# A change to a kernel

A Trainium2 kernel in raw Bass. Each change is traced through the code before it is run; then its result is given, and at the end why.

## The inputs

From the reference program:

~~~python
kernel_name = 'mk_seq_preln_d1_jaxref_r4_0d9228'
~~~

The reference program's inputs, by name, type and shape:

~~~text
L0_attn_x: float32 [2, 2048, 256]
L0_attn_Wq: float32 [256, 256]
L0_attn_bq: float32 [256]
L0_attn_Wk: float32 [256, 256]
L0_attn_bk: float32 [256]
L0_attn_Wv: float32 [256, 256]
L0_attn_bv: float32 [256]
L0_attn_Wo: float32 [256, 256]
L0_attn_bo: float32 [256]
L0_attn_nrope_freq: float32 [1]
L0_ffn_gate_w: float32 [8, 256]
L0_ffn_w_up: float32 [8, 768, 256]
L0_ffn_w_down: float32 [8, 256, 384]
L0_ffn_sg_gate: float32 [384, 256]
L0_ffn_sg_up: float32 [384, 256]
L0_ffn_sg_down: float32 [256, 384]
~~~

## The kernel

This version passes the check below. Parts that the changes do not touch are left out, as marked.

~~~python
import concourse.bass as bass
from concourse import mybir
from contextlib import ExitStack
import numpy as np
def add_ffn_kernel(nc, x, wq, bq, wk, bk, wv, bv, wo, bo, freq, gate_t, experts, out):
    F32, F16, I32, U32 = mybir.dt.float32, mybir.dt.float16, mybir.dt.int32, mybir.dt.uint32
    ALU, ACT, AX = mybir.AluOpType, mybir.ActivationFunctionType, mybir.AxisListType
    ds = bass.ds
    P = 128
    N, D = x.shape
    B, H, HD = 2, 4, 64
    T = N // B
    NT, TB = N // P, T // P
    KD = D // P
    QB = 512
    NQ = T // QB
    NK = T // P
    HP = H // 2
    NBLK = B * NQ * HP
    RH = HD // 4
# ... lines 21 to 27 stand in the diff
    UPW = KD * 2 * FF
    DNW = 3 * D
    EARLY = 6
# ... lines 31 to 37 stand in the diff
    ROT = 2.0 * np.pi / (T - 1)
    ctx = ExitStack()
    with ctx:
        def sb(name, shape, dt):
            return ctx.enter_context(nc.sbuf_tensor(name, shape, dt))
        def sem(name):
            return ctx.enter_context(nc.semaphore(name))
        UP16 = EARLY * UPW * 2
        QK16 = H * T
        wide = sb("wide", [P, UP16 + 4 * QK16 + 2 * TB * D], F16)
        UPC, DNC = NE * UPW * 2, NE * DNW * 2
        w_up = wide[:, 0:UPC]
        w_dn = wide[:, UPC:UPC + DNC]
        xrow = wide[:, UPC + DNC:UPC + DNC + NT * ROW].rearrange("p (t n) -> p t n", t=NT)
        xs = xrow[:, :, 2:ROW]
        K1 = wide[:, UP16:UP16 + QK16].rearrange("p (h t) -> p h t", h=H)
        K2 = wide[:, UP16 + QK16:UP16 + 2 * QK16].rearrange("p (h t) -> p h t", h=H)
        Q1 = wide[:, UP16 + 2 * QK16:UP16 + 3 * QK16].rearrange("p (h t) -> p h t", h=H)
        Q2 = wide[:, UP16 + 3 * QK16:UP16 + 4 * QK16].rearrange("p (h t) -> p h t", h=H)
        V = wide[:, UP16 + 4 * QK16:].bitcast(F32).rearrange("p (t d) -> p t d", t=TB)
        xres = sb("xres", [P, NT, D], F32)
# ... lines 59 to 66 left out
        wqkv = sb("wqkv", [P, 2, KD, 3 * D], F16)
# ... lines 68 to 70 left out
        cos = sb("cos", [P, TB, RH], F32)
        sin = sb("sin", [P, TB, RH], F32)
# ... lines 73 to 85 left out
        ang = stage[:, 0, 0:TB * RH].rearrange("p (t j) -> p t j", t=TB)
        empty_ids = stage[:, 1, 0:SLOT_TILES * MT // P].bitcast(U32)
        wst = ring[:, 0:KD * 3 * D].rearrange("p (k n) -> p k n", k=KD)
# ... lines 89 to 98 left out
        zt = sb("zt", [P, ROW], F16)
# ... lines 100 to 106 left out
        wts = sb("wts", [P, 2, NT], F32)
        exid = sb("exid", [P, SLOT_TILES], I32)
        slots = nc.dram_tensor("slots", (SLOT_TILES * MT, ROW), F16, kind="Internal").ap()
        ytok = nc.dram_tensor("ytok", (2 * N + SLOT_TILES * MT, D), F32, kind="Internal").ap()
# ... lines 111 to 119 left out
        qlps = half(6)[0:HD, 512:1024].rearrange("p (h c) -> p h c", h=H)
        kps = half(7)[:, 0:512].rearrange("p (h c) -> p h c", h=H)
        mtps = half(7).rearrange("p (h c) -> p h c", h=2)
        pvps = banks[6]
        def upc(m, part):
# ... lines 125 to 131 stand in the diff
        ra_ready = sem("ra_ready"); rope_done = sem("rope_done")
        hi_done = sem("hi_done"); qlo_done = sem("qlo_done"); tr_q = sem("tr_q"); tr_k = sem("tr_k")
        q_stored = sem("q_stored"); k_stored = sem("k_stored")
        a_ready = sem("a_ready"); max_done = sem("max_done"); m8_done = sem("m8_done")
        negm = sem("negm"); mT_ready = sem("mT_ready"); mrow = sem("mrow")
        s_ready = sem("s_ready"); exp_done = sem("exp_done"); pv_done = sem("pv_done")
        pacc = sem("pacc"); dacc = sem("dacc"); accp_free = sem("accp_free")
        den_ready = sem("den_ready"); recip_done = sem("recip_done"); pv_copied = sem("pv_copied")
        ot_ready = sem("ot_ready"); wo_ready = sem("wo_ready"); wo_added = sem("wo_added")
        bo_added = sem("bo_added"); st_in = [sem(f"st_in{s}") for s in range(2)]; wh_done = sem("wh_done"); wl_done = sem("wl_done")
        z_out = sem("z_out"); e_out = sem("e_out"); done = sem("done"); g_in = sem("g_in")
        st2 = sem("st2"); rs2 = sem("rs2"); xn2_ready = sem("xn2_ready"); hi2 = sem("hi2"); lo2 = sem("lo2")
        t2_ready = sem("t2_ready"); xf_ready = sem("xf_ready"); lg_ready = sem("lg_ready"); top_v = sem("top_v")
        top_i = sem("top_i"); lg_kept = sem("lg_kept"); rch = sem("rch"); cnt_in = sem("cnt_in"); cnt = sem("cnt"); ew = sem("ew")
        placed = sem("placed"); routed = sem("routed"); w2_in = [sem(f"w2_in{s}") for s in range(4)]; w2h = sem("w2h"); w2l = sem("w2l")
# ... lines 147 to 153 stand in the diff
            return not (isinstance(k, int) and k < 2)
        def schedule(e, b, *stages):
            def tick(k):
                for ahead, stage_ in stages:
                    if 0 <= k + ahead < TB:
# ... lines 159 to 167 left out
        def row_sums(dve, t):
            nc.vector.bn_stats(stats[:, ds(t, 1), :].rearrange("p a n -> p (a n)"),
                               xres[:, ds(t, 1), :].rearrange("p a d -> p (a d)")).then_inc(sums_done, 1)
        def moments(dve, t, c):
            st, mu, va = stats[:, ds(t, TB), :], mean[:, ds(t, TB)], var[:, :]
            dve.wait_ge(sums_done, c * TB + TB)
            nc.vector.tensor_tensor(dm[:, :], st[:, :, 1], st[:, :, 4], ALU.subtract).then_inc(mom, 1)
            nc.vector.tensor_tensor(mu, st[:, :, 1], st[:, :, 4], ALU.add).then_inc(mom, 1)
            nc.vector.tensor_tensor(va, st[:, :, 2], st[:, :, 5], ALU.add).then_inc(mom, 1)
            dve.wait_ge(mom, c * 7 + 3)
            nc.vector.tensor_tensor(dm[:, :], dm[:, :], dm[:, :], ALU.mult).then_inc(mom, 1)
            nc.vector.tensor_scalar(mu, mu, 0.5, None, ALU.mult).then_inc(mom, 1)
            dve.wait_ge(mom, c * 7 + 5)
            nc.vector.scalar_tensor_tensor(out=va, in0=dm[:, :], scalar=D / 4.0, in1=va,
                                           op0=ALU.mult, op1=ALU.add).then_inc(mom, 1)
            dve.wait_ge(mom, c * 7 + 6)
            nc.vector.tensor_scalar(va, va, 1.0 / D, EPS, ALU.mult, ALU.add).then_inc(mom, 1)
        def moments_root(act, c):
            act.wait_ge(mom, c * 7 + 7)
            nc.scalar.activation(var[:, :], var[:, :], ACT.Sqrt).then_inc(root, 1)
        def moments_end(dve, t, c):
            dve.wait_ge(root, c * 3 + 1)
            nc.vector.reciprocal(var[:, :], var[:, :]).then_inc(root, 1)
            dve.wait_ge(root, c * 3 + 2)
            nc.vector.tensor_copy(rstd[:, ds(t, TB)], var[:, :]).then_inc(root, 1)
            dve.wait_ge(root, c * 3 + 3)
# ... lines 194 to 203 left out
                block(n + q * 2 + 1, b, q, 1, (q + 1, 0), False, m)
                block(n + q * 2 + 2, b, q + 1, 0, (q + 1, 1), True, m + 1)
            block(n + 2 * NQ - 1, b, NQ - 1, 1, None, False, None)
            last(n, b)
        block_ = nc.Block()
# ... lines 209 to 219 stand in the diff
            zrows = slots.rearrange("(c n p) d -> c p n d", p=P, n=13)
            for c in range(SLOT_TILES * MT // P // 13):
                sp.dma_start(zrows[c], zt[:, :].unsqueeze(1).broadcast_to([P, 13, ROW])).then_inc(z_out, 16)
            sp.wait_ge(z_out, 16 * 6)
            sp.dma_start(slots[:, 0:2].rearrange("(c p) n -> p c n", p=P),
                         empty_ids.bitcast(F16).rearrange("p (c n) -> p c n", n=2)).then_inc(e_out, 16)
            for i in range(2):
                if i == 0:
                    sp.wait_ge(dch, 8)
                else:
                    sp.wait_ge(e_out, 16)
                sp.dma_start(stage[:, i, :], experts[:, i * CH:(i + 1) * CH]).then_inc(st_in[i], 16)
            with sp.Fori(0, EARLY - 1) as i:
                for j in range(2):
                    sp.wait_ge(wl_done, i * 2 + j + 1)
                    sp.dma_start(stage[:, j, :], experts[:, ds((i * 2 + j + 2) * CH, CH)]).then_inc(st_in[j], 16)
        @block_.gpsimd
        def _(pool):
# ... lines 238 to 256 left out
            pool.iota(empty_ids, pattern=[[P, SLOT_TILES * MT // P]], base=2 * N, channel_multiplier=1).then_inc(pset, 1)
# ... lines 258 to 261 left out
            pool.iota(iot[:, SLOT_TILES:SLOT_TILES + 16], pattern=[[MT, 16]], base=0, channel_multiplier=0,
# ... lines 263 to 271 left out
            def rope(b, k, s):
                g = b * TB + k
                X = qk[s].rearrange("p (h c j) -> p h c j", h=2 * H, c=4)[:, :, 2:4, :]
                cb = cos[:, ds(k, 1), :].unsqueeze(2).broadcast_to([P, 2 * H, 2, RH])
                sbb = sin[:, ds(k, 1), :].unsqueeze(2).broadcast_to([P, 2 * H, 2, RH])
                pool.wait_ge(qk_ready, g + 1)
                pool.wait_ge(rope_done, (g) * 2 + AHEAD)
                pool.tensor_tensor(ra, X, cb, ALU.mult).then_inc(ra_ready, 1)
                pool.tensor_tensor(rb, X, sbb, ALU.mult).then_inc(ra_ready, 1)
# ... lines 281 to 283 left out
            def prologue(n, b):
                pool.wait_ge(xn_ready, b * TB + TB)
                bo4 = bo_sb[:, :].unsqueeze(1).broadcast_to([P, 4, D])
                for c in range(4):
                    xs = xres[:, ds(b * TB + 4 * c, 4), :]
                    pool.tensor_tensor(xs, xs, bo4, ALU.add).then_inc(bo_added, 1)
            def block(n, b, q, hp, nxt, add, m):
                pool.wait_ge(accp_free, n + 1)
                for j in range(1, 13):
                    pool.wait_ge(exp_done, n * NK + j + 1)
                    if j == 1:
                        pool.tensor_tensor(accp[:, :, :], Pr[:, 0, :, :], Pr[:, 1, :, :], ALU.add).then_inc(pacc, 1)
# ... lines 296 to 302 stand in the diff
                schedule(pool, b, (PROJ, rope))
                blocks(pool, b, prologue, block, lambda n, b: None)
        @block_.scalar
        def _(act):
# ... lines 307 to 311 left out
                              v.rearrange("(a n) -> a n", a=1).broadcast_to([P, D])).then_inc(b_in, 16)
            act.dma_start(bo_sb[:, :], bo.rearrange("(a n) -> a n", a=1).broadcast_to([P, D])).then_inc(b_in, 16)
            act.wait_ge(f_in, 16)
            nc.scalar.activation(sm[:, 1:2], sm[:, 0:1], ACT.Exp, scale=-1.0).then_inc(aset, 1)
            act.wait_ge(dch, 3)
# ... lines 317 to 329 stand in the diff
                if reused(k):
                    act.wait_ge(xtp_ready, g - 1)
                nc.scalar.activation(xh[s][:, 0, :], xn[s], ACT.Copy).then_inc(xhi_ready, 1)
            def s1b(b, k, s):
                g = b * TB + k
# ... lines 335 to 337 left out
                nc.scalar.activation(xT[s], xtp[s], ACT.Copy).then_inc(xt_ready, 1)
            def s3(b, k, s):
# ... lines 340 to 343 left out
                nc.scalar.activation(qtok[s].rearrange("p h (a c) -> p h a c", a=2),
                                     qv.unsqueeze(2).broadcast_to([P, H, 2, HD]), ACT.Copy).then_inc(hi_done, 1)
                nc.scalar.activation(ktok[s][:, :, 0:HD], kv, ACT.Copy).then_inc(hi_done, 1)
            def s3b(b, k, s):
                g = b * TB + k
                act.wait_ge(tr_q, g + 1)
                nc.scalar.activation(Q1[:, :, ds(k * P, P)], q1ps, ACT.Copy).then_inc(q_stored, 1)
                nc.scalar.activation(Q2[0:HD, :, ds(k * P, P)], qlps, ACT.Copy).then_inc(q_stored, 1)
            def none(*a):
                pass
            def block(n, b, q, hp, nxt, add, m):
                for kt in range(NK):
# ... lines 356 to 364 left out
                    nc.scalar.activation(Pr[:, kt % 4, :, :], spair(kt % 2), ACT.Exp, scale=HD ** -0.5).then_inc(exp_done, 1)
                    if kt == 5 and m is not None:
                        act.wait_ge(st_in[1 - hp], b * ((NQ - 1) * 16) + (q + (hp == 1)) * 16)
                        nc.scalar.activation(upc(m, 0), stage[:, 1 - hp, :], ACT.Copy, scale=XS_).then_inc(wh_done, 1)
                act.wait_ge(pv_done, n + 1)
                act.wait_ge(ot_ready, n + AHEAD)
                nc.scalar.activation(pvraw[:, :], pvps, ACT.Copy).then_inc(pv_copied, 1)
            with act.Fori(0, B) as b:
                schedule(act, b, (SPLIT, s1), (TURNX, s1b), (SPLITQK, s3), (STORE, s3b))
                blocks(act, b, none, block, lambda n, b: moments_root(act, b + 1))
# ... lines 375 to 382 stand in the diff
            link(nc.vector.tensor_scalar(sm[:, 2:3], sm[:, 1:2], 1.0, None, ALU.add))
            link(nc.vector.reciprocal(sm[:, 3:4], sm[:, 2:3]))
            link(nc.vector.tensor_scalar(sm[:, 4:5], sm[:, 3:4], SDT, MINB, ALU.mult, ALU.add))
# ... lines 386 to 407 stand in the diff
                                           op0=ALU.mult, op1=ALU.subtract).then_inc(ln_ready, 1)
            dve.wait_ge(ln_ready, 1)
            dve.wait_ge(b_in, 64)
            nc.vector.sem_inc(dacc, 3)
            for ahead in (ot_ready, recip_done, k_stored, wo_added):
                dve.sem_inc(ahead, AHEAD)
            def s1(b, k, s):
# ... lines 415 to 417 left out
                nc.vector.tensor_scalar(xn[s], xres[:, ds(g, 1), :].rearrange("p a d -> p (a d)"),
                                        mean[:, ds(g, 1)], rstd[:, ds(g, 1)], ALU.subtract, ALU.mult).then_inc(xn_ready, 1)
# ... lines 420 to 423 left out
            def s2(b, k, s):
# ... lines 425 to 428 left out
                nc.vector.scalar_tensor_tensor(out=qk[s], in0=banks[2 * s], scalar=1.0 / WS, in1=bias[:, 0:2 * D],
                                               op0=ALU.mult, op1=ALU.add).then_inc(qk_ready, 1)
                nc.vector.scalar_tensor_tensor(out=V[:, ds(k, 1), :].rearrange("p a d -> p (a d)"),
                                               in0=banks[2 * s + 1][:, 0:D], scalar=1.0 / WS,
                                               in1=bias[:, 2 * D:3 * D], op0=ALU.mult, op1=ALU.add).then_inc(v_ready, 1)
# ... lines 434 to 448 left out
            def max_col(n):
# ... lines 450 to 452 left out
                nc.vector.tensor_scalar(mt[:, :, HD:HD + 1], m8[:, :].unsqueeze(2), -1.0, None, ALU.mult).then_inc(negm, 1)
# ... lines 454 to 459 left out
            def normed(n, hp):
                dve.wait_ge(recip_done, n * 4 + AHEAD)
                dve.wait_ge(pv_copied, n + AHEAD)
                nc.vector.tensor_tensor(OT[:, hp, :], pvraw[:, :], recip[:, :], ALU.mult).then_inc(ot_ready, 1)
            def add_out(b, q, r):
                dve.wait_ge(wo_ready, (b * NQ + q) * 2 + r + 1)
                xs = xres[:, ds(b * TB + q * 4 + 2 * r, 2), :]
# ... lines 467 to 472 left out
            def block(n, b, q, hp, nxt, add, m):
                for kt in range(NK):
# ... lines 475 to 486 left out
                    if hp and 8 <= kt < 12:
                        if kt == 8:
                            dve.wait_ge(x_in[1], 32)
                            dve.wait_ge(wo_added, b * (2 * NQ) + AHEAD)
                        row_sums(dve, b * -TB + (q * 4 + (TB + kt - 8)))
# ... lines 492 to 495 left out
                    if kt == 12 and m is not None:
                        dve.wait_ge(wh_done, m + 1)
                        nc.vector.scalar_tensor_tensor(out=upc(m, 1), in0=stage[:, 1 - hp, :], scalar=XS_, in1=upc(m, 0),
                                                       op0=ALU.mult, op1=ALU.subtract).then_inc(wl_done, 1)
# ... lines 500 to 521 left out
        def _(pe):
# ... lines 523 to 601 left out
            def block(n, b, q, hp, nxt, add, m):
                for kt in range(NK):
                    rows = rows_of(kt) if nxt else []
# ... lines 605 to 716 left out
        def _(sp):
            def piece(i, j):
                o = i * (2 * CH) + (2 * EARLY + j) * CH if j < 2 else i * (2 * DNW) + source(j - 2)
                sp.dma_start(st_w[j], experts[:, ds(o, CH)]).then_inc(w2_in[j], 16)
            for j in range(4):
                piece(0, j)
            with sp.Fori(0, LATE // 2 - 1) as i:
                for j in range(4):
                    sp.wait_ge(w2l, i * 4 + (j + 1))
                    piece(i + 1, j)
            for j in range(NE - LATE):
                sp.wait_ge(w2l, 2 * LATE - 4 + j + 1)
                sp.dma_start(st_w[j], experts[:, source(LATE + j):source(LATE + j + 1)]).then_inc(w2_in[j], 16)
# ... lines 730 to 737 left out
        def _(act):
            act.sem_inc(xf_ready, 4)
            def high(t, s):
                act.wait_ge(xn2_ready, t + 1)
                nc.scalar.activation(xs[:, ds(t, 1), 0:D], xn2[s].unsqueeze(1), ACT.Copy).then_inc(hi2, 1)
            def columns(t, s):
                act.wait_ge(t2_ready, t + 1)
                act.wait_ge(lg_ready, t + 1)
                nc.scalar.activation(xf[s], banks[s][:, 0:D].rearrange("p (k c) -> p k c", k=KD), ACT.Copy).then_inc(xf_ready, 1)
            def weights(i, j):
                act.wait_ge(w2_in[j], i * 16 + 16)
                if j < 2:
                    nc.scalar.activation(late(i * 2 + j, 0), st_w[j], ACT.Copy, scale=XS_).then_inc(w2h, 1)
                else:
                    nc.scalar.activation(dnc(i * 2 + (j - 2), 0), st_w[j].rearrange("p (k d) -> p k d", k=3), ACT.Copy,
                                         scale=XS_).then_inc(w2h, 1)
            def rest():
                for j in range(NE - LATE):
                    act.wait_ge(w2_in[j], 16 * (LATE // 2 + 1))
                    nc.scalar.activation(dnc(LATE + j, 0), st_w[j].rearrange("p (k d) -> p k d", k=3), ACT.Copy,
                                         scale=XS_).then_inc(w2h, 1)
            flow(act, [(3, high), (2, columns)], weights=weights, middle=lambda: moments_root(act, 3), rest=rest)
# ... lines 760 to 776 left out
        def _(dve):
            def norm(t, s):
# ... lines 779 to 781 left out
                nc.vector.tensor_scalar(xn2[s], xres[:, ds(t, 1), :].rearrange("p a d -> p (a d)"),
                                        mean[:, ds(t, 1)], rstd[:, ds(t, 1)], ALU.subtract, ALU.mult).then_inc(xn2_ready, 1)
            def split(dst_low, dst_high, src, c):
                dve.wait_ge(w2h, c)
                nc.vector.scalar_tensor_tensor(out=dst_low, in0=src, scalar=XS_, in1=dst_high,
                                               op0=ALU.mult, op1=ALU.subtract).then_inc(w2l, 1)
# ... lines 788 to 793 left out
            def middle():
                moments(dve, TB, 3)
                moments_end(dve, TB, 3)
            def rest():
                for j in range(NE - LATE):
# ... lines 799 to 801 left out
            flow(dve, [(4, norm)], early=lambda t: row_sums(dve, t + TB), weights=weights, middle=middle, rest=rest)
# ... lines 803 to 805 left out
        XT = [part(0, s, 512).bitcast(F16).rearrange("p (a c t) -> p a c t", a=2, c=KD) for s in range(2)]
        SG = [part(1024, s, MT) for s in range(2)]
        HF = [part(1536, s, MT) for s in range(2)]
        HH = [part(2048, s, 384).bitcast(F16).rearrange("p (f t) -> p f t", f=3) for s in range(2)]
        HL = [part(2816, s, 384).bitcast(F16).rearrange("p (f t) -> p f t", f=3) for s in range(2)]
# ... lines 811 to 820 stand in the diff
                up(*at(i, j), (lambda: load(*at(i + 1, j + 1))) if more else None,
                   (lambda: (down(*at(i - 1, j - 1)), evac(*at(i - 1, j - 1)))) if before else None)
# ... lines 823 to 839 stand in the diff
        nothing = lambda *a: None
        moe = nc.Block()
        moe.__enter__()
        @moe.sync
        def _(sp):
            for h in range(2):
                sp.wait_ge(scat[h], 16 * 2 * (NT // 2))
            for j in range(2):
                sp.dma_start(xr[j], slots[j * MT:(j + 1) * MT, :].rearrange("(u p) n -> p u n", p=P)).then_inc(xr_in[j], 16)
            def rows_in(i, j):
                sp.wait_ge(ids_kept, i * 2 + (j + 1))
                sp.dma_start(xr[j], slots[ds((i * 2 + j + 2) * MT, MT), :].rearrange("(u p) n -> p u n", p=P)).then_inc(xr_in[j], 16)
# ... lines 852 to 869 stand in the diff
            pool.wait_ge(e_out, 16)
            ids_of = wide[:, UPC + DNC:UPC + DNC + NT * ROW].bitcast(U32).rearrange("p (t n) -> p t n", t=NT)[:, :, 0]
            TH = NT // 2
            for k in range(2):
                for h in range(2):
                    if k:
                        pool.wait_ge(scat[h], 16 * TH)
                    pool.iota(ids_of[:, h * TH:(h + 1) * TH], pattern=[[2 * P, TH]], base=h * TH * 2 * P + k,
                              channel_multiplier=2).then_inc(ids_set, 1)
                    pool.wait_ge(ids_set, 2 * k + h + 1)
# ... lines 880 to 884 left out
            def keep_ids(t, s, loads):
                pool.wait_ge(xtT, t + (S1 + 1))
                pool.wait_ge(xr_in[s], loads)
                if not (isinstance(t, int) and t < 2):
                    pool.wait_ge(ids_moved, t - 1)
                pool.tensor_tensor(kept[:, s, :].unsqueeze(2), xr[s][:, :, 0:2].bitcast(U32),
                                   zt[:, 0:4].bitcast(U32).unsqueeze(2), ALU.add).then_inc(ids_kept, 1)
            def move_ids(t, s, stores):
                pool.wait_ge(ids_kept, t + 1)
                if not (isinstance(t, int) and t < 1):
                    pool.wait_ge(y_read, t + S1)
                if stores is not None:
                    pool.wait_ge(y_out[s], stores)
                pool.tensor_tensor(ids[:, s, :], kept[:, s, :], zt[:, 0:4].bitcast(U32), ALU.add).then_inc(ids_moved, 1)
            def products_out(s):
                for u in range(2):
                    pool.indirect_dma_start(out=ytok, out_offset=bass.IndirectOffsetOnAxis(ap=ids[:, s, u:u + 1], axis=0),
                                            in_=ys[s][:, u, :], in_offset=None).then_inc(y_out[s], 16)
            keep_ids(0, 0, 16), keep_ids(1, 1, 16), move_ids(0, 0, None)
            keep_ids(2, 0, 32), move_ids(1, 1, None), products_out(0)
            with pool.Fori(0, RT // 2 - 1) as i:
# ... lines 906 to 908 left out
            move_ids(RT - 1, 0, 32 * (RT // 2)), products_out(1)
            pool.wait_ge(y_read, S1 + RT)
            pool.wait_ge(ids_moved, RT)
            products_out(0)
        @moe.scalar
        def _(act):
            def make(shared):
                def load(t, s, c):
                    act.wait_ge(xtT, c + 1)
                    nc.scalar.activation(XT[s], half(4 + s).rearrange("p (a c t) -> p a c t", a=2, c=KD), ACT.Copy).then_inc(xte, 1)
                def up(t, s, c, mid, late_):
                    for f in range(3):
                        act.wait_ge(g_ready, c * 3 + f + 1)
                        nc.scalar.activation(SG[fs(s, f)], banks[fs(s, f)][:, 0:MT], ACT.Silu, scale=1.0 / XS_).then_inc(silu, 1)
                        act.wait_ge(h_ready, c * 3 + f + 1)
                        nc.scalar.activation(HH[s][:, f, :], HF[fs(s, f)], ACT.Copy).then_inc(hh_ready, 1)
                        if f == 0 and mid:
                            mid()
                        if f == 1 and late_:
                            late_()
                def evac(t, s, c):
                    if shared:
                        return
                    act.wait_ge(y_ready, c + 1)
                    act.wait_ge(ids_moved, t + 1)
                    nc.scalar.activation(ys[s], banks[6 + s].rearrange("p (u d) -> p u d", u=2), ACT.Copy).then_inc(y_read, 1)
                return load, up, nothing, evac
            act.wait_ge(rch, 1)
            nc.scalar.activation(edif, dif, ACT.Exp).then_inc(ew, 1)
            tiles(act, *make(True), 0, 0, S1)
            tiles(act, *make(False), 0, S1, RT)
            tiles(act, *make(True), S1, S1 + RT, ST - S1)
        @moe.vector
        def _(dve):
            chain = [0]
            def link(ins):
                chain[0] += 1
                ins.then_inc(rch, 1)
                dve.wait_ge(rch, chain[0])
# ... lines 948 to 953 left out
            link(nc.vector.tensor_tensor(dif, v8[:, :, 1], v8[:, :, 0], ALU.subtract))
            dve.wait_ge(top_i, NT)
            link(nc.vector.tensor_copy(i8f, i8[:, :, 0:2]))
            for k in range(2):
                link(nc.vector.tensor_tensor(oh[k], iot[:, 0:8].unsqueeze(1).broadcast_to([P, NT, 8]),
                                             i8f[:, :, k:k + 1].broadcast_to([P, NT, 8]), ALU.is_equal))
            nc.vector.tensor_tensor(m16.rearrange("p (t e) -> p t e", e=8), oh[0], oh[1], ALU.add).then_inc(cnt_in, 1)
            link(nc.vector.memset(one, 1.0))
            dve.wait_ge(cnt, 1)
            link(nc.vector.tensor_copy(tot, banks[7][:, 0:NT * 8].rearrange("p (t e) -> p e t", e=8)))
            for e in range(8):
                link(nc.vector.tensor_tensor_scan(inc[:, e, :], one, tot[:, e, :], 0.0, ALU.mult, ALU.add))
            link(nc.vector.tensor_tensor(cmp, inc[:, :, NT - 1:NT].broadcast_to([P, 8, 16]),
                                         iot[:, SLOT_TILES:SLOT_TILES + 16].unsqueeze(1).broadcast_to([P, 8, 16]), ALU.is_gt))
            link(nc.vector.tensor_reduce(nt, cmp, AX.X, ALU.add))
            link(nc.vector.tensor_tensor_scan(endt, one[:, 0:8], nt, 0.0, ALU.mult, ALU.add))
            link(nc.vector.tensor_tensor(start, endt, nt, ALU.subtract))
            link(nc.vector.tensor_scalar(start, start, float(MT), None, ALU.mult))
            link(nc.vector.tensor_tensor(inc, inc, tot, ALU.subtract))
            link(nc.vector.tensor_tensor(inc, inc, start.unsqueeze(2).broadcast_to([P, 8, NT]), ALU.add))
            link(nc.vector.tensor_tensor(off, banks[6][:, 0:NT * 8].rearrange("p (t e) -> p t e", e=8),
                                         inc.rearrange("p e t -> p t e"), ALU.add))
            for k in range(2):
                link(nc.vector.tensor_tensor(prod[k], oh[k], off, ALU.mult))
                link(nc.vector.tensor_reduce(posf[:, k, :], prod[k], AX.X, ALU.add))
            link(nc.vector.tensor_copy(pos[:, :, :], posf))
            dve.sem_inc(placed, 1)
            link(nc.vector.tensor_tensor(tcmp, iot[:, 0:SLOT_TILES].unsqueeze(2).broadcast_to([P, SLOT_TILES, 7]),
                                         endt[:, 0:7].unsqueeze(1).broadcast_to([P, SLOT_TILES, 7]), ALU.is_ge))
            link(nc.vector.tensor_reduce(exf, tcmp, AX.X, ALU.add))
            link(nc.vector.tensor_copy(exid[:, :], exf))
            dve.wait_ge(ew, 1)
            link(nc.vector.tensor_scalar(dif, edif, 1.0, None, ALU.add))
            link(nc.vector.reciprocal(dif, dif))
# ... lines 988 to 996 stand in the diff
                        dve.wait_ge(hh_ready, c * 3 + f + 1)
                        nc.vector.tensor_tensor(HL[s][:, f, :], HF[fs(s, f)], HH[s][:, f, :], ALU.subtract).then_inc(hl_ready, 1)
                        if f == 1 and late_:
                            late_()
                def evac(t, s, c):
                    if not shared:
                        return
                    dve.wait_ge(y_ready, c + 1)
                    x2 = xres[:, ds(t * 2, 2), :].rearrange("p u d -> p (u d)")
                    nc.vector.scalar_tensor_tensor(out=x2, in0=banks[6 + s], scalar=XS_ ** -2, in1=x2,
                                                   op0=ALU.mult, op1=ALU.add).then_inc(y_read, 1)
# ... lines 1008 to 1029 stand in the diff
            def make(shared):
                def expert(t):
                    return NE - 1 if shared else pe.value_load(exid[0:1, ds(t, 1)], min_val=0, max_val=NE - 2)
                def load(t, s, c):
                    if not shared:
# ... lines 1035 to 1037 left out
                    for a in range(2):
                        for ch in range(KD):
                            for u in range(2):
                                src = xs[:, ds(t * 2 + u, 1), :].rearrange("p a n -> p (a n)") if shared else xr[s][:, u, 2:ROW]
# ... lines 1042 to 1044 left out
                    m.then_inc(xtT, 1)
                def up(t, s, c, mid, late_):
                    pe.wait_ge(xte, c + 1)
                    e = expert(t)
                    for f in range(3):
                        for gu, sm_ in ((0, g_ready), (1, u_ready)):
                            b_ = banks[2 * gu + fs(s, f)][:, 0:MT]
# ... lines 1052 to 1054 left out
                            for wp, xp in ((0, 0), (0, 1), (1, 0)):
                                for ch in range(KD):
                                    o = ch * 4 * FF + wp * 2 * FF + gu * FF + f * P
                                    m = nc.tensor.matmul(b_, w_up[:, ds(e * (2 * UPW) + o, P)], XT[s][:, xp, ch, :],
# ... lines 1059 to 1065 left out
                def down(t, s, c):
                    e = expert(t)
                    pe.wait_ge(hl_ready, c * 3 + 3)
                    if not (isinstance(c, int) and c < 2):
                        pe.wait_ge(y_read, c - 1)
# ... lines 1071 to 1079 left out
                return load, up, down, nothing
# ... lines 1081 to 1083 left out
            tiles(pe, *make(True), 0, 0, S1)
            pe.wait_ge(routed, 1)
            tiles(pe, *make(False), 0, S1, RT)
            tiles(pe, *make(True), S1, S1 + RT, ST - S1)
        moe.__exit__(None, None, None)
_INS = ["x", "wq", "bq", "wk", "bk", "wv", "bv", "wo", "bo", "freq", "gate_t", "experts"]
def kernel(L0_attn_x, L0_attn_Wq, L0_attn_bq, L0_attn_Wk, L0_attn_bk, L0_attn_Wv, L0_attn_bv, L0_attn_Wo, L0_attn_bo,
# ... lines 1091 to 1096 left out
    D, P = x.shape[-1], 128
    sg = _np.concatenate([_np.asarray(L0_ffn_sg_gate), _np.asarray(L0_ffn_sg_up)], 0)[None]
    up = _np.concatenate([_np.asarray(L0_ffn_w_up), sg], 0)
    up = up.transpose(0, 2, 1).reshape(up.shape[0], D // P, P, -1).transpose(2, 0, 1, 3).reshape(P, -1)
    down = _np.concatenate([_np.asarray(L0_ffn_w_down), _np.asarray(L0_ffn_sg_down)[None]], 0)
    down = down.transpose(0, 2, 1).reshape(down.shape[0], -1, P, D).transpose(2, 0, 1, 3).reshape(P, -1)
    given = dict(x=x.reshape(-1, D), wq=L0_attn_Wq, bq=L0_attn_bq, wk=L0_attn_Wk, bk=L0_attn_bk, wv=L0_attn_Wv,
                 bv=L0_attn_bv, wo=L0_attn_Wo, bo=L0_attn_bo, freq=L0_attn_nrope_freq,
                 gate_t=_np.asarray(L0_ffn_gate_w).T, experts=_np.concatenate([up, down], 1))
# ... lines 1106 to 1115 left out
~~~

## The check

Each version is built for the chip and then run in the instruction-level simulator with its race detector on. The run must end, and the outputs must be finite and agree with the reference within bounds. A version can fail by a data race, a semaphore race, a deadlock, NaN or inf, wrong values, a read of memory that it has not written, or a refusal by the build. The simulator fills memory that was never written with NaN and refuses most reads of bytes that still belong to an earlier tile.

## Change 1, to the kernel above

~~~diff
--- before.py
+++ after.py
@@ -21,7 +21,6 @@
     EPS = 1e-5
     AHEAD = 1
     ROW = 2 + 2 * D
-    GS = 4
     WS = 16.0
     XS_ = 32.0
     NE, FF = 9, 384
@@ -31,7 +30,7 @@
     CH = 2 * FF
     MT = 256
     SHARED_TILES = N // MT
-    S1 = 10
+    S1 = 12
     SLOT_TILES = 2 * N // MT + 7
     SDT = (10000.0 - (1.0 - 17 / 100.0) * 10000.0) * 2.0
     MINB = (1.0 - 17 / 100.0) * 10000.0
@@ -125,7 +124,7 @@
             return w_up[:, ds(m * (4 * FF) + part * 2 * FF, 2 * FF)]
         x_in = [sem(f"x_in{b}") for b in range(B)]; f_in = sem("f_in"); w_in = sem("w_in"); b_in = sem("b_in"); k_in = sem("k_in")
         pset = sem("pset"); dset = sem("dset"); aset = sem("aset"); ln_ready = sem("ln_ready")
-        dch = sem("dch"); sums_done = sem("sums_done"); mom = sem("mom"); root = sem("root")
+        dch = sem("dch"); sums_done = sem("sums_done"); mom = sem("mom"); w_high = sem("w_high"); pcos = sem("pcos"); root = sem("root")
         xn_ready = sem("xn_ready"); xhi_ready = sem("xhi_ready"); xlo_ready = sem("xlo_ready")
         xtp_ready = sem("xtp_ready"); xt_ready = sem("xt_ready")
         qkv_ready = sem("qkv_ready"); qk_ready = sem("qk_ready"); v_ready = sem("v_ready")
@@ -147,7 +146,7 @@
         scat = [sem(f"scat{h}") for h in range(2)]; xr_in = [sem(f"xr_in{s}") for s in range(2)]; xtT = sem("xtT"); xte = sem("xte")
         g_ready = sem("g_ready"); u_ready = sem("u_ready"); silu = sem("silu"); h_ready = sem("h_ready")
         hh_ready = sem("hh_ready"); hl_ready = sem("hl_ready"); y_ready = sem("y_ready"); y_read = sem("y_read")
-        y_out = [sem(f"y_out{s}") for s in range(2)]; gat = [sem(f"gat{s}") for s in range(GS)]; ids_set = sem("ids_set"); ids_kept = sem("ids_kept"); ids_moved = sem("ids_moved")
+        y_out = [sem(f"y_out{s}") for s in range(2)]; gat = [sem(f"gat{g}") for g in range(SHARED_TILES)]; ids_set = sem("ids_set"); ids_kept = sem("ids_kept"); ids_moved = sem("ids_moved")
         comb1 = sem("comb1"); comb2 = sem("comb2")
         NORM, SPLIT, TURNX, PROJ, SPLITQK, STORE = 5, 4, 3, 2, 1, 0
         def reused(k):
@@ -209,11 +208,13 @@
         block_.__enter__()
         @block_.sync
         def _(sp):
-            for c in range(4):
+            def rows(c):
                 sp.dma_start(xres[:, 8 * c:8 * c + 8, :],
                              x[c * 1024:(c + 1) * 1024, :].rearrange("(t p) d -> p t d", p=P)).then_inc(x_in[c // 2], 16)
+            rows(0), rows(1)
             for i, w in enumerate((wq, wk, wv)):
                 sp.dma_start(wst[:, :, i * D:(i + 1) * D], w.rearrange("(k p) n -> p k n", p=P)).then_inc(w_in, 16)
+            rows(2), rows(3)
             sp.dma_start(wo_sb[:, :, :], wo.rearrange("(k p) n -> p k n", p=P)).then_inc(k_in, 16)
             sp.dma_start(gate[:, :, :], gate_t.rearrange("(k p) e -> p k e", p=P)).then_inc(g_in, 16)
             sp.wait_ge(pset, 13)
@@ -296,7 +297,11 @@
                     else:
                         pool.wait_ge(pacc, n * 12 + j - 1 + AHEAD)
                         pool.tensor_tensor(accp[:, :, :], accp[:, :, :], Pr[:, j % 4, :, :], ALU.add).then_inc(pacc, 1)
-            pool.wait_ge(dch, 10)
+            pool.wait_ge(aset, 5)
+            pool.tensor_tensor(cos[:, :, :], cos[:, :, :], cos[:, :, :], ALU.mult).then_inc(pcos, 1)
+            pool.wait_ge(pcos, 1)
+            pool.tensor_scalar(cos[:, :, :], cos[:, :, :], -2.0, 1.0, ALU.mult, ALU.add).then_inc(pcos, 1)
+            pool.wait_ge(pcos, 2)
             pool.wait_ge(k_in, 16)
             pool.wait_ge(b_in, 64)
             with pool.Fori(0, B) as b:
@@ -317,13 +322,12 @@
             nc.scalar.activation(sm[:, 5:6], sm[:, 4:5], ACT.Ln).then_inc(aset, 1)
             act.wait_ge(dch, 4)
             nc.scalar.activation(jpos[:, 0:RH], jpos[:, 0:RH], ACT.Exp, scale=-1.0 / RH).then_inc(aset, 1)
-            act.wait_ge(dch, 7)
+            act.wait_ge(w_in, 48)
+            nc.scalar.activation(wqkv[:, 0, :, :], wst, ACT.Copy, scale=WS).then_inc(w_high, 1)
+            moments_root(act, 0)
+            act.wait_ge(dch, 8)
             nc.scalar.activation(sin[:, :, :], sin[:, :, :], ACT.Sin).then_inc(aset, 1)
-            act.wait_ge(dch, 8)
             nc.scalar.activation(cos[:, :, :], cos[:, :, :], ACT.Sin).then_inc(aset, 1)
-            moments_root(act, 0)
-            act.wait_ge(w_in, 48)
-            nc.scalar.activation(wqkv[:, 0, :, :], wst, ACT.Copy, scale=WS).then_inc(aset, 1)
             def s1(b, k, s):
                 g = b * TB + k
                 act.wait_ge(xn_ready, g + 1)
@@ -375,8 +379,8 @@
         @block_.vector
         def _(dve):
             chain = [0]
-            def link(ins):
-                chain[0] += 1
+            def link(ins, n=1):
+                chain[0] += n
                 ins.then_inc(dch, 1)
                 dve.wait_ge(dch, chain[0])
             dve.wait_ge(aset, 1)
@@ -386,22 +390,19 @@
             dve.wait_ge(aset, 2)
             dve.wait_ge(pset, 4)
             link(nc.vector.tensor_scalar(jpos[:, 0:RH], jpos[:, 0:RH], sm[:, 5:6], None, ALU.mult))
+            dve.wait_ge(x_in[0], 32)
+            for t in range(TB):
+                row_sums(dve, t)
+            moments(dve, 0, 0)
             dve.wait_ge(aset, 3)
             link(nc.vector.tensor_tensor(ang, jpos[:, RH:RH + TB].unsqueeze(2).broadcast_to([P, TB, RH]),
                                          jpos[:, 0:RH].unsqueeze(1).broadcast_to([P, TB, RH]), ALU.mult))
             PI = 3.1415925
-            link(nc.vector.tensor_scalar(sin[:, :, :], ang, -ROT, float(np.pi), ALU.mult, ALU.add))
-            link(nc.vector.tensor_scalar(sin[:, :, :], sin[:, :, :], PI, -PI, ALU.min, ALU.max))
-            link(nc.vector.tensor_scalar(cos[:, :, :], ang, ROT / 2, PI, ALU.mult, ALU.min))
-            dve.wait_ge(aset, 5)
-            link(nc.vector.tensor_tensor(cos[:, :, :], cos[:, :, :], cos[:, :, :], ALU.mult))
-            link(nc.vector.tensor_scalar(cos[:, :, :], cos[:, :, :], -2.0, 1.0, ALU.mult, ALU.add))
-            dve.wait_ge(x_in[0], 32)
-            for t in range(TB):
-                row_sums(dve, t)
-            moments(dve, 0, 0)
+            nc.vector.tensor_scalar(cos[:, :, :], ang, ROT / 2, PI, ALU.mult, ALU.min).then_inc(dch, 1)
+            link(nc.vector.tensor_scalar(sin[:, :, :], ang, -ROT, float(np.pi), ALU.mult, ALU.add), 2)
+            nc.vector.tensor_scalar(sin[:, :, :], sin[:, :, :], PI, -PI, ALU.min, ALU.max).then_inc(dch, 1)
             moments_end(dve, 0, 0)
-            dve.wait_ge(aset, 6)
+            dve.wait_ge(w_high, 1)
             nc.vector.scalar_tensor_tensor(out=wqkv[:, 1, :, :].rearrange("p k n -> p (k n)"),
                                            in0=wst.rearrange("p k n -> p (k n)"), scalar=WS,
                                            in1=wqkv[:, 0, :, :].rearrange("p k n -> p (k n)"),
@@ -811,10 +812,14 @@
         xr = [stage[:, :, :].rearrange("p a n -> p (a n)").bitcast(F16)[:, s * 2 * ROW:(s + 1) * 2 * ROW]
               .rearrange("p (u n) -> p u n", u=2) for s in range(2)]
         ys = [accd[:, s, :].rearrange("p (u d) -> p u d", u=2) for s in range(2)]
-        gbuf = [wide[:, UPC + DNC + s * 8 * D:UPC + DNC + (s + 1) * 8 * D].bitcast(F32)
-                .rearrange("p (t k d) -> p t k d", t=2, k=2) for s in range(GS)]
+        GROW = 8 * D
+        G0 = 4
+        assert G0 * GROW <= 2 * S1 * ROW and (SHARED_TILES - G0) * GROW <= (NE - 1) * 2 * UPW
+        gbuf = [(wide[:, UPC + DNC + g * GROW:UPC + DNC + (g + 1) * GROW] if g < G0
+                 else w_up[:, (g - G0) * GROW:(g - G0 + 1) * GROW])
+                .bitcast(F32).rearrange("p (t k d) -> p t k d", t=2, k=2) for g in range(SHARED_TILES)]
         ST, RT = SHARED_TILES, SLOT_TILES
-        def tiles(e, load, up, down, evac, t0, c0, n, also=None):
+        def tiles(e, load, up, down, evac, t0, c0, n, written_out=False):
             def at(i, j):
                 return t0 + i, (c0 + j) % 2, c0 + i
             def step(i, j, more=True, before=True):
@@ -823,17 +828,13 @@
             load(*at(0, 0))
             step(0, 0, before=False)
             step(1, 1)
-            if also:
-                also(1)
-            pairs = 0 if also else (n - 3) // 2
+            pairs = 0 if written_out else (n - 3) // 2
             if pairs:
                 with e.Fori(0, pairs) as i:
                     for j in range(2):
                         step(i * 2 + (j + 2), j)
             for k in range(2 * pairs + 2, n):
                 step(k, k, more=k < n - 1)
-                if also:
-                    also(k)
             down(*at(n - 1, n - 1)), evac(*at(n - 1, n - 1))
         def fs(s, f):
             return (s + f) % 2
@@ -852,18 +853,16 @@
             with sp.Fori(0, RT // 2 - 1) as i:
                 rows_in(i, 0), rows_in(i, 1)
             rows_in(RT // 2 - 1, 0)
-            sp.wait_ge(xtT, S1 + RT)
+            sp.wait_ge(y_read, S1 + RT)
             for s in range(2):
                 sp.wait_ge(y_out[s], 32 * ((RT + 1 - s) // 2))
-            for c in range(ST + GS):
-                if c >= GS:
-                    g = c - GS
-                    sp.wait_ge(comb2, 2 * g + 2)
-                    sp.dma_start(out[g * MT:(g + 1) * MT, :].rearrange("(t p) d -> p t d", p=P),
-                                 xres[:, 2 * g:2 * g + 2, :]).then_inc(done, 16)
-                if c < ST:
-                    sp.dma_start(gbuf[c % GS], ytok[c * 2 * MT:(c + 1) * 2 * MT, :]
-                                 .rearrange("(t p k) d -> p t k d", p=P, k=2)).then_inc(gat[c % GS], 16)
+            for g in range(ST):
+                sp.dma_start(gbuf[g], ytok[g * 2 * MT:(g + 1) * 2 * MT, :]
+                             .rearrange("(t p k) d -> p t k d", p=P, k=2)).then_inc(gat[g], 16)
+            for g in range(ST):
+                sp.wait_ge(comb2, 2 * g + 2)
+                sp.dma_start(out[g * MT:(g + 1) * MT, :].rearrange("(t p) d -> p t d", p=P),
+                             xres[:, 2 * g:2 * g + 2, :]).then_inc(done, 16)
             sp.wait_ge(done, 16 * ST)
         @moe.gpsimd
         def _(pool):
@@ -988,9 +987,15 @@
             link(nc.vector.tensor_scalar(wts[:, 0, :], dif, XS_ ** -2, None, ALU.mult))
             link(nc.vector.tensor_tensor(wts[:, 1, :], edif, wts[:, 0, :], ALU.mult))
             dve.sem_inc(routed, 1)
-            def make(shared):
+            def beside(k, f):
+                return max(0, 3 * k + f - 4)
+            def make(shared, more=None):
                 def up(t, s, c, mid, late_):
                     for f in range(3):
+                        if more:
+                            k = c - S1 - RT
+                            for g in range(beside(k, f - 1), beside(k, f)):
+                                more(g)
                         dve.wait_ge(silu, c * 3 + f + 1)
                         dve.wait_ge(u_ready, c * 3 + f + 1)
                         nc.vector.tensor_tensor(HF[fs(s, f)], banks[2 + fs(s, f)][:, 0:MT], SG[fs(s, f)], ALU.mult).then_inc(h_ready, 1)
@@ -1008,22 +1013,18 @@
                 return nothing, up, nothing, evac
             def combine(g):
                 dve.wait_ge(y_read, S1 + RT if g < S1 else g + RT + 1)
-                dve.wait_ge(gat[g % GS], 16 * (g // GS + 1))
+                dve.wait_ge(gat[g], 16)
                 for k in range(2):
                     for u in range(2):
                         t = 2 * g + u
                         if k:
                             dve.wait_ge(comb1, t + 1)
-                        nc.vector.scalar_tensor_tensor(out=xres[:, t, :], in0=gbuf[g % GS][:, u, k, :], scalar=wts[:, k, t:t + 1],
+                        nc.vector.scalar_tensor_tensor(out=xres[:, t, :], in0=gbuf[g][:, u, k, :], scalar=wts[:, k, t:t + 1],
                                                        in1=xres[:, t, :], op0=ALU.mult, op1=ALU.add).then_inc(comb2 if k else comb1, 1)
-            with_tile = {1: (0, 1), 2: (2, 3), 3: (4, 5, 6), 4: (7, 8), 5: (9, 10)}
-            def beside(k):
-                for g in with_tile.get(k, ()):
-                    combine(g)
             tiles(dve, *make(True), 0, 0, S1)
             tiles(dve, *make(False), 0, S1, RT)
-            tiles(dve, *make(True), S1, S1 + RT, ST - S1, beside)
-            for g in range(11, ST):
+            tiles(dve, *make(True, combine), S1, S1 + RT, ST - S1, written_out=True)
+            for g in range(beside(ST - S1 - 1, 2), ST):
                 combine(g)
         @moe.tensor
         def _(pe):
~~~

### Trace

**Step 1. Hunks in order.**
- `GS` is removed and `S1` goes from 10 to 12.
- Semaphores `w_high` and `pcos` are new. `gat` grows from 4 to `SHARED_TILES` = 16.
- Sync, first block: `wq/wk/wv` move between the two halves of `x`.
- Pool: the last two `cos` operations move here from the vector queue, with `aset` 5 replacing `dch` 10.
- Scalar: the `wqkv` high copy (now on `w_high`) and `moments_root(act, 0)` move ahead of the two `Sin`.
- Vector: `link` takes `n`, row sums and moments move before `ang`, and `cos` is computed before `sin`.
- MoE: `gbuf` becomes 16 buffers, 4 in `xrow` and 12 in `w_up`. `tiles` loses `also`.
- Sync tail: it waits on `y_read`, issues all gathers, then the stores.
- Vector tail: `combine` calls go inside `up` through `beside(k, f)`.

**Step 2. Constants.** D = H*HD = 256, KD = 2, N = 4096, NT = 32, UPW = 1536, DNW = 768, ROW = 514, ST = 16, RT = 39. So UPC = 27648 and DNC = 13824. The semaphores listed come to 119 after the change, under the 256 on the core, of which some are reserved. Space closes.

**Step 3. `dch` counts.** Links 1 to 4 are unchanged and `ang` is 5. The `cos` operation raises to 6. `link(sin, 2)` sets `chain` to 7 and waits for 7, so both are complete before the clip reads `sin`. The clip raises to 8.
- Is `ang`, which lies in `stage[:, 0]`, still read when Sync loads `stage[0]` after `sp.wait_ge(dch, 8)`? Its readers are increments 6 and 7, already waited for. Closed.
- Scalar waits for 8 before either `Sin`, which covers both inputs.
- No printed wait for `dch` 9 or 10 remains; Pool's was replaced.

**Step 4. Can the start-up chain cycle?** Scalar raises `aset` to 3 after `dch` 4. It then waits `w_in` 48 (Sync issues those loads without waiting), copies, and waits `mom` 7. Vector needs `x_in[0]` 32 for the moments, which are the first two row loads. It finishes the seven `mom` steps before it waits `aset` 3. Scalar raises `root` to 1 and waits `dch` 8. Vector reaches 8 without waiting on `root`; only `moments_end` does that. Then `aset` becomes 4 and 5. No cycle.

**Step 5. `aset` 6 and `w_high`.** The high copy was the sixth increment. Vector now waits `w_high` 1 before it reads `wqkv[:, 0]`, so the low part is ordered. TensorE's opening lines are left out; the printed `ln_ready` signal still follows both halves.

**Step 6. `cos` on Pool.** `pool.wait_ge(aset, 5)` follows both `Sin`, which Scalar completes in order, so `sin` is covered as well. The square raises `pcos` to 1, the scale waits for 1, and rope waits for 2. Operands are fp32 in SBUF, in place, with no PSUM. The skill's GPSIMD page says consecutive Pool instructions are no barrier across cores; here each core reads its own partitions and the waits are there anyway.
- Does Vector still touch `cos`? Its printed writes end with `dch` 6, before Scalar. Some of its lines are left out.
- Does Pool's new wait hold back `pset` 13? The printed iotas come earlier in its queue. Closed.

**Step 7. `x` order.** `rows(0), rows(1)` raise `x_in[0]` to 32, and `rows(2), rows(3)` raise `x_in[1]` to 32. The indexing is unchanged.

**Step 8. `S1` = 12 through the tile loops.** Shared tiles have c = 0..11, routed ones 12..50, shared again 51..54. Slots are c % 2. The routed start stays even and the last start stays odd, so hard-coded slots such as `keep_ids(0, 0, 16)` still match. For n = 12, pairs = 4 covers 2..9, then k = 10, 11. For n = 4, (4-3)//2 = 0 on every engine, so `written_out` agrees with the others and `c` is a Python integer in `c - S1 - RT`.

**Step 9. `gbuf` ranges.** GROW = 2048 fp16, which is 1024 fp32 = 2*2*256. The first four use 8192 elements of `xrow`. Rows 24..31, needed by tiles 12..15, start at 24*514 = 12336. The assert holds, 8192 <= 12336. The other twelve use 24576, and 8*2*1536 = 24576. Equality passes, and the shared expert 8 starts at 8*3072 = 24576. Neither region touches what c = 51..54 read.

**Step 10. Is a gather able to overwrite routed weights still in use?** Sync waits `y_read` 51. Each routed evacuation waits `y_ready`, raised after that tile's `up` and `down` on TensorE. Thus 51 proves the `up` reads of c = 50 are finished, provided the 51 increments are tiles 0..50.

`y_read` comes from Vector (shared) and Scalar (routed). Could Vector's tile 51 arrive before Scalar's tile 50? Vector evacuates 51 inside `up(52)` after f = 1, having waited `silu` 52*3+2. Scalar issues that `Silu` after `evac(50)`, and the skill's PSUM page states strict FIFO for ScalarE. At the other seam, Scalar's `evac(12)` follows `h_ready` for tile 13, which Vector raises after its `evac(11)`. The count is unambiguous.

The scatter out of `xrow` was already waited for by Sync through `scat`.

**Step 11. `ytok`.** Waits remain `y_out[0]` 32*20 = 640 and `y_out[1]` 32*19 = 608, covering 20 and 19 tiles of two DMAs each. Every gather follows them. Each `gat[g]` has one DMA and a wait of 16, the full increment the DMA page requires.

**Step 12. `beside`.** k = 0 gives none. k = 1: only f = 2, with range(0, 1), so combine 0. k = 2: 1, 2, 3. k = 3: 4, 5, 6. Afterwards range(7, 16). Each g occurs once, in order.
- For `comb1`, g = 6 starts at 12, reaches 14, and its waits are 13 and 14.
- `comb2` wait 2g+2 gives 2 for the first store and 32 for the last.

**Step 13. Does `combine` read `xres` before the shared addition, or deadlock?** For g < 12 it waits 51, beyond every early evacuation. For g = 12 it waits 52, for g = 15 it waits 55; these follow the last `evac` in Vector's queue. Combine 0 at c = 52 waits `gat[0]`, which needs `y_read` 51 and Pool's products. Pool needs `y_read` 51 and `ids_moved` 39, neither dependent on later Vector work. Sync issues all gathers before waiting on `comb2`. No cycle.

**Step 14. Stores and neighbours.** A store of group g reads two `xres` rows after their final write; later combines and evacuations write other rows. Combines in the middle of `up` touch neither `SG`, `HF`, `HH` nor a PSUM bank.

**Step 15. Weighing.** No printed line gives a fault. The riskiest access is the gather into `w_up`, whose fit is exact and whose ordering is closed by `sp.wait_ge(y_read, S1 + RT)` with Scalar's queue order behind it. What remains is any left-out wait on renumbered `aset`, and any left-out use of `cos`. The forecast is a pass.

Verdict before the run: it passes the check (chance of passing: 86 in 100).

### Result

The version passed the check.

## Why change 1 passed

A near version deadlocked:

~~~text
DeadlockException: Deadlock detected!
simulate(): machine quiescent with 7 timeline(s) still parked — deadlock:
  Core 0: DVE waits for an instruction of its own.
  The program has branches, so an instruction said to be still to come may never run.
  Core 0: DVE is stuck at I-7110 (TensorScalarPtr, kernel.py:1020): comb1 (Sem215) is 28 and must be >= 29. DVE I-7115 (TensorScalarPtr, kernel.py:1020) would add 1, but comes 3 instructions after this wait, on the same engine; 1 more instruction would add to it.
[cut]
~~~

From that version to this one (the hunks that bear on the fault; 6 others are left out):

~~~diff
--- before.py
+++ after.py
@@ -31,5 +31,5 @@
     MT = 256
     SHARED_TILES = N // MT
-    S1 = 10
+    S1 = 12
     SLOT_TILES = 2 * N // MT + 7
     SDT = (10000.0 - (1.0 - 17 / 100.0) * 10000.0) * 2.0
@@ -1023,5 +1025,5 @@
             tiles(dve, *make(False), 0, S1, RT)
             tiles(dve, *make(True, combine), S1, S1 + RT, ST - S1, written_out=True)
-            for g in range(beside(ST - S1, 0), ST):
+            for g in range(beside(ST - S1 - 1, 2), ST):
                 combine(g)
         @moe.tensor
~~~

The place that breaks most easily is the hand-off between combines issued inside `up` and those left for the tail. Inside, each tile runs `range(beside(k, f - 1), beside(k, f))`, so the last tile, `k = ST - S1 - 1`, ends at `beside(ST - S1 - 1, 2)`. The tail starts exactly there. With `S1 = 12` that is `beside(3, 2)` = 9 + 2 - 4 = 7: 0 to 6 inside, 7 to 15 after.

The near version started the tail at `beside(ST - S1, 0)`. With `S1 = 10` the loop ended at `beside(5, 2)` = 13, having done 0 to 12, while the tail began at `beside(6, 0)` = 14. Combine 13 was never issued. `comb1` stood at 26; combine 14's two `k = 0` operations made it 28, and its first `k = 1` wait, `t + 1` with t = 28, asked for 29. The message shows 28 against 29, and I-7115, likely combine 15's first operation, sits behind the wait on the same queue.

The rule comes from the code: `comb1` waits use absolute t, so every g must run once, in order. By the same arithmetic, the old bound with `S1 = 12` would skip 7 (not run).

On a chip. No chip run of this version is shown, and a pass in the simulator leaves that open.

The trace in hindsight. The forecast was right. Step 12 decided it: it runs `beside` for each k, gets 0, then 1 to 3, then 4 to 6, and a tail of 7 to 15, and checks `comb1` for g = 6 (12 to 14, waits 13 and 14). Recounted, this holds. Step 15 ranks the gather into `w_up` as riskiest, whereas the near run broke at the tail bound.

Rechecked: 119 semaphores; 8192 <= 12336; 24576 on both sides; 640 and 608; `y_read` waits 51, 52 and 55.

Steps 5, 6 and 15 rest partly on left-out lines; the pass settles those doubts for the simulator only.

To carry over. When loop work is interleaved by a cumulative bound and finished in a tail, compute the last bound inside the loop and the tail's first index with real numbers. If a later wait needs every item up to its absolute index, one skipped item parks the queue.
